# A change to a kernel

A Trainium2 kernel in raw Bass. Each change is traced through the code before it is run; then its result is given, and at the end why.

## The inputs

From the reference program:

~~~python
kernel_name = 'mk_vit_tower_d2_tok_img512_r4_66d335'
~~~

The reference program's inputs, by name, type and shape:

~~~text
x: float32 [8, 32, 32, 29]
L0_tok_W: float32 [29, 128]
L0_attn_Wq: float32 [128, 128]
L0_attn_bq: float32 [128]
L0_attn_Wk: float32 [128, 128]
L0_attn_bk: float32 [128]
L0_attn_Wv: float32 [128, 128]
L0_attn_bv: float32 [128]
L0_attn_Wo: float32 [128, 128]
L0_attn_bo: float32 [128]
L0_attn_gamma: float32 [128]
L0_attn_beta: float32 [128]
L0_ffn_attn_w: float32 [128, 1]
L0_ffn_attn_b: float32 [1]
L0_ffn_gate_w: float32 [128, 8]
L0_ffn_gate_b: float32 [8]
L0_ffn_w1: float32 [8, 128, 512]
L0_ffn_b1: float32 [8, 512]
L0_ffn_w2: float32 [8, 512, 128]
L0_ffn_b2: float32 [8, 128]
L1_attn_W_qkv: float32 [128, 384]
L1_attn_b_qkv: float32 [384]
L1_attn_W_proj: float32 [128, 128]
L1_attn_b_proj: float32 [128]
L1_ffn_Wr: float32 [128, 8]
L1_ffn_W1: float32 [8, 128, 512]
L1_ffn_b1: float32 [8, 512]
L1_ffn_W2: float32 [8, 512, 128]
L1_ffn_b2: float32 [8, 128]
~~~

## The kernel

This version passes the check below. Parts that the changes do not touch are left out, as marked.

~~~python
from contextlib import ExitStack
import concourse.bass as bass
from concourse import mybir
F32 = mybir.dt.float32
F32R = mybir.dt.float32r
BF16 = mybir.dt.bfloat16
I32 = mybir.dt.int32
U32 = mybir.dt.uint32
ALU = mybir.AluOpType
ACT = mybir.ActivationFunctionType
AX = mybir.AxisListType.X
P = 128
EPS = 1e-5
CH = 512
TPC = CH // P
ROW = P + 2
LIMIT = 60.0
class Tally:
    def __init__(self, start, parity=0):
        self.start, self.count, self.parity = start, 0, parity
    def next(self):
        self.count += 1
        return self.start + self.count
    def buffer(self):
        return (self.parity + self.count + 1) % 2
    def ends(self, count):
        assert self.count == count, (self.count, count)
# ... lines 28 to 30 left out
    def sb(self, name, shape, dt=F32):
        return self.ctx.enter_context(self.nc.sbuf_tensor(f"{self.tag}_{name}", shape, dt))
    def ps(self, name, shape):
        return self.ctx.enter_context(self.nc.psum_tensor(f"{self.tag}_{name}", shape, F32))
    def sem(self, name):
        return self.ctx.enter_context(self.nc.semaphore(f"{self.tag}_{name}"))
def split_f32r(nc, eng, hi, lo, src):
    nc.vector.tensor_copy(hi, src)
    eng.drain()
    return nc.vector.tensor_tensor(lo, src, hi.bitcast(F32), ALU.subtract)
def product(nc, out, w_hi, w_lo, x_hi, x_lo, first=True, last=True):
    nc.tensor.matmul(out, w_lo, x_hi, start=first, stop=False)
    nc.tensor.matmul(out, w_hi, x_lo, start=False, stop=False)
    return nc.tensor.matmul(out, w_hi, x_hi, start=False, stop=last)
def normalise(nc, dve, src, dst, stat, mv, veps, rs, var_done, rs_done, n, tiles=TPC):
    for i in range(tiles):
        nc.vector.bn_stats(stat[:, i, :], src(i))
    dve.drain()
    for i in range(tiles):
        nc.vector.bn_aggr(mv[:, i, :], stat[:, i, :])
    dve.drain()
    nc.vector.tensor_scalar(veps[:, :], mv[:, :, 1], EPS, None, ALU.add).then_inc(var_done, 1)
    dve.wait_ge(rs_done, n)
    for i in range(tiles):
        last = nc.vector.tensor_scalar(dst(i), src(i), mv[:, i, 0:1], rs[:, i:i + 1], ALU.subtract, ALU.mult)
    return last
def moments(nc, dve, src, stat, mv, veps, var_done, tiles=TPC):
    for i in range(tiles):
        nc.vector.bn_stats(stat[:, i, :], src(i))
    dve.drain()
    for i in range(tiles):
        nc.vector.bn_aggr(mv[:, i, :], stat[:, i, :])
    dve.drain()
    nc.vector.tensor_scalar(veps[:, :], mv[:, :, 1], EPS, None, ALU.add).then_inc(var_done, 1)
def standardise(nc, src, dst, mv, rs, tiles=TPC):
    for i in range(tiles):
        last = nc.vector.tensor_scalar(dst(i), src(i), mv[:, i, 0:1], rs[:, i:i + 1], ALU.subtract, ALU.mult)
    return last
def embed_and_attend(nc, H, ident, half, mean1, rstd1, score1, ins, B, S, D, NH):
    DH = D // NH
    T = S // P
    KT = NH
    F = ins["xT"].shape[0]
    CPB = S // CH
# ... lines 75 to 99 left out
    with ExitStack() as ctx:
# ... lines 101 to 111 left out
        bcol = c.sb("bcol", [D, 2])
        brow = c.sb("brow", [P, 5, D])
        nT = [c.sb(f"nT{ch}", [D, CH]) for ch in range(CPB)]
        nT_hi, nT_lo = ([c.sb(f"{n}{ch}", [D, CH], F32R) for ch in range(CPB)] for n in ("nT_hi", "nT_lo"))
        qf = [[c.sb(f"{n}f{ch}", [D, CH]) for ch in range(CPB)] for n in "qk"]
        sq = [[c.sb(f"{n}sq{ch}", [D, CH], BF16) for ch in range(CPB)] for n in "qk"]
# ... lines 118 to 134 left out
        dk = [nc.dram_tensor(f"kparts{p}", [D, 2, 2, HALF], F32).ap() for p in range(2)]
        psS = [c.ps(f"psS{p}", [P, 2, CH]) for p in range(NSC)]
        psO, psA = c.ps("psO", [P, CH]), c.ps("psA", [P, CH])
# ... lines 138 to 149 left out
        def rounds(batch):
            for b in range(B):
                batch(b, b % 2, b > 0, b + 1 < B)
# ... lines 153 to 333 left out
            def scores(b, par, u):
                if u >= UNITS:
                    b, par, u = b + 1, 1 - par, u - UNITS
                if u == 0:
                    pe.wait_ge(stack_in, (b + 1) * STACK)
                    pe.wait_ge(guard_in, (b + 1) * GUARD)
                hp, rest = divmod(u, UPP)
                a, kt = divmod(rest, KT)
                for p in range(2):
                    last = nc.tensor.matmul(psS[score_buffer(u)][:, p, :], ks[par][64 * p:64 * p + KG, kt, hp * P:(hp + 1) * P],
                                            queries(par, hp, p, a), start=True, stop=True)
                last.then_inc(qk_done, 1)
# ... lines 346 to 356 left out
            def turn(pair):
                pe.wait_ge(o_evac, pair + 2)
                for i in range(4):
                    last = nc.tensor.transpose(psA[:, i * P:(i + 1) * P], o_sb[:, i * P:(i + 1) * P], ident[:, :])
                last.then_inc(ht_ps, 1)
# ... lines 362 to 366 left out
            def project(pair):
                pe.wait_ge(ctxT_done, pair + 1)
                for p in range(2):
                    last = nc.tensor.matmul(psA[:, p * P:(p + 1) * P], ctxT[:, p, :], w_raw[:, 3, :], start=True, stop=True)
                last.then_inc(op_done, 1)
# ... lines 372 to 612 left out
def rank(nc, dve, out, more, same, p, lower):
    shape = list(more.shape)
    mine, theirs = p.unsqueeze(3).broadcast_to(shape), p.unsqueeze(2).broadcast_to(shape)
    nc.vector.tensor_tensor(more, theirs, mine, ALU.is_gt)
    nc.vector.tensor_tensor(same, theirs, mine, ALU.is_equal)
    dve.drain()
    nc.vector.tensor_tensor(same, same, lower.unsqueeze(1).broadcast_to(shape), ALU.mult)
    dve.drain()
    nc.vector.tensor_tensor(more, more, same, ALU.add)
    dve.drain()
    return nc.vector.tensor_reduce(out, more, AX, ALU.add)
class Items:
    def __init__(self, R, rounds, per_x, per_w):
        self.R, self.rounds, self.per_x, self.per_w = R, rounds, per_x, per_w
# ... lines 627 to 645 left out
def expert_items(nc, c, block, items, ident, rows, raw1, raw2, rawb1, rawb2, out_func, rows_wait, rows_next, weigh,
                 raw1_in, raw2_in, w1_done, w2_done, x_ps, t_ps, NB, D):
    HID = NB * P
    R = items.R
    x_hi, x_lo = ([c.sb(f"{n}{i}", [D, CH], F32R) for i in range(2)] for n in ("x_hi", "x_lo"))
# ... lines 651 to 658 left out
    psX = c.ps("psX", [P, CH])
    psT = c.ps("psT", [P, CH])
    hi_done, x_done, h_ps, g_done, lo_done, y_ps, y_done, t_read = (c.sem(n) for n in "hi_done x_done h_ps g_done lo_done y_ps y_done t_read".split())
# ... lines 662 to 665 left out
        def hidden(it, k, then=None):
# ... lines 667 to 677 left out
        def first_bits(it, k):
            j = items.x_of(it, k)
            act.wait_ge(x_ps, j + 1)
            nc.scalar.activation(x_hi[xb(it, k)][:, :], psX[:, :], ACT.Copy).then_inc(hi_done, 1)
# ... lines 682 to 751 left out
        def split_x(it, k):
            j, b = items.x_of(it, k), xb(it, k)
            dve.wait_ge(hi_done, j + 1)
            nc.vector.tensor_tensor(x_lo[b][:, :], psX[:, :], x_hi[b][:, :].bitcast(F32), ALU.subtract).then_inc(x_done, 1)
# ... lines 756 to 798 left out
    E = ins["w1"].shape[0]
    T = S // P
    NT = B * T
    K = 2
# ... lines 803 to 805 left out
        attn_b, ones = c.sb("attn_b", [P, 1]), c.sb("ones", [P, P])
# ... lines 807 to 813 left out
        lg, pr = c.sb("lg", [B, E]), c.sb("pr", [B, 1, E])
        nmx, sm, rsm = c.sb("nmx", [B, 1]), c.sb("sm", [B, 1]), c.sb("rsm", [B, 1])
        beats, ties, rk = c.sb("beats", [B, 1, E, E]), c.sb("ties", [B, 1, E, E]), c.sb("rk", [B, 1, E])
        lower = c.sb("lower", [P, E, E])
        places = c.sb("places", [P, 2, K, E])
        sel, val = c.sb("sel", [B, K, E]), c.sb("val", [B, K, E])
# ... lines 820 to 822 left out
        psX, psT = c.ps("psX", [P, CH]), c.ps("psT", [P, CH])
        tab_in, mx_done, pool_done, exp_done, gate_out, gate_in, pe_gate, dve_gate = (c.sem(n) for n in (
            "tab_in mx_done pool_done exp_done gate_out gate_in pe_gate dve_gate").split())
# ... lines 826 to 920 left out
def sequence_experts(nc, H, ident, mean1, rstd1, gate, chosen, ins, B, S, D):
    E, _, HID = ins["w1"].shape
    NB = HID // P
    T = S // P
    CPB = S // CH
    K = 2
    assert NB == 4 and CPB == 2
    with ExitStack() as ctx:
# ... lines 929 to 934 left out
        step, f_done, x_ps, t_ps, w1_done, w2_done = (c.sem(n) for n in "step f_done x_ps t_ps w1_done w2_done".split())
# ... lines 936 to 939 left out
        def _(sp):
            def load(b, r, which):
                e = sp.value_load(chosen[0:1, bass.ds(b * K + r, 1)], min_val=0, max_val=E - 1)
                if which == 1:
                    sp.dma_start(raw1[r][:, :], ins["w1"][bass.ds(e, 1), :, :].rearrange("o d h -> d (o h)")).then_inc(raw1_in[r], 16)
                    sp.dma_start(rawb1[r][:, :], ins["b1"][bass.ds(e, 1), :, :].rearrange("o p n -> p (o n)")).then_inc(raw1_in[r], 16)
                else:
                    sp.dma_start(raw2[r][:, :, :], ins["w2"][bass.ds(e, 1), :, :].rearrange("o (n p) d -> p (o n) d", p=P)).then_inc(raw2_in[r], 16)
                    sp.dma_start(rawb2[r][:, :], ins["b2"][bass.ds(e, 1), :].rearrange("o p -> p o")).then_inc(raw2_in[r], 16)
# ... lines 949 to 951 left out
            with sp.Fori(0, B - 1) as b:
                for r in range(K):
                    for which, done in ((1, w1_done), (2, w2_done)):
                        sp.wait_ge(done, b * K + (r + 1))
                        sp.sem_inc(step, 1)
                        load(b + 1, r, which)
        def rows_wait(pe, it, k):
            pe.wait_ge(f_done, items.x_of(it, k) + 1)
        def rows_next(dve, it, k, does):
            if items.new_x((k + 3) % items.R) and does(3):
                b, k = items.at(it, k, 3)
                j, ch = items.x_of(b, k), k // K
                if not (isinstance(j, int) and j == 0):
                    dve.wait_ge(x_ps, j)
# ... lines 966 to 969 left out
                last.then_inc(f_done, 1)
        def weigh(dve, psT, b, k):
            ch, r = divmod(k, K)
            dve.wait_ge(t_ps, b * items.R + (k + 3))
            out = H[:, bass.ds(b * T + ch * TPC, TPC), :]
            return nc.vector.scalar_tensor_tensor(out, psT[:, :].rearrange("p (i d) -> p i d", d=D), gate[:, bass.ds(b, 1), r], out,
                                                  ALU.mult, ALU.add)
        expert_items(nc, c, block, items, ident, lambda it, k: f, raw1, raw2, rawb1, rawb2, ACT.Gelu, rows_wait, rows_next, weigh,
# ... lines 978 to 984 stand in the diff
    T = S // P
    G = SB // SG
    E = ins["Wr"].shape[1]
# ... lines 988 to 993 stand in the diff
        f, xT = [c.sb(f"f{p}", [P, T, D]) for p in range(2)], c.sb("xT", [D, S])
        x_hi, x_lo = c.sb("x_hi", [D, S], F32R), c.sb("x_lo", [D, S], F32R)
        w_qk, w_v, w_proj, w_r = c.sb("w_qk", [D, 2, D]), c.sb("w_v", [D, D]), c.sb("w_proj", [D, D]), c.sb("w_r", [D, E])
# ... lines 997 to 1003 stand in the diff
        qk = [c.sb(n, [D, S]) for n in ("q", "k")]
        v = c.sb("v", [P, G, D])
        mx, sm = c.sb("mx", [P, G]), c.sb("sm", [P, G])
# ... lines 1007 to 1162 stand in the diff
                        last = nc.tensor.matmul(psS[a * SB:(a + 1) * SB, g * SB:(g + 1) * SB], place(qk[0], g * SG + a), place(qk[1], g * SG + a),
                                                start=True, stop=True)
                last.then_inc(s_ps, 1)
            def attend(b):
# ... lines 1167 to 1173 stand in the diff
                    last.then_inc(o_ps, 1)
# ... lines 1175 to 1253 stand in the diff
                nc.vector.reciprocal(sm[:, :], sm[:, :])
# ... lines 1255 to 1340 stand in the diff
    M = B * S // CH
    with ExitStack() as ctx:
        c = Core(nc, ctx, "g1")
        ones = c.sb("ones", [P, P])
        n_f, n_i = c.sb("n_f", [1, 1, E]), c.sb("n_i", [1, E], I32)
        mark, upto = c.sb("mark", [1, E, M]), c.sb("upto", [1, E, E])
        tiles, ends = c.sb("tiles", [1, 1, E]), c.sb("ends", [1, 1, E])
# ... lines 1348 to 1353 left out
        tab_in, ready, n_ps, counted, done, padded = (c.sem(n) for n in "tab_in ready n_ps counted done padded".split())
        with nc.Block() as block:
            @block.sync
            def _(sp):
                for dst, n in ((upto[:, :, :], "upto"), (steps[:, :, :], "steps"), (number[:, :], "number"), (pad_place[:, :, :], "pad_place")):
                    sp.dma_start(dst, ins[n]).then_inc(tab_in, 16)
                sp.wait_ge(done, 1)
                for e in range(E + 1):
                    first = e * STRIDE if e == E else e * STRIDE + sp.value_load(n_i[0:1, e:e + 1], min_val=0, max_val=B * S)
                    sp.dma_start(queue[bass.ds(first, CH), :].rearrange("(p i) c -> p i c", p=P), pad[:, :, :]).then_inc(padded, 16)
                sp.wait_ge(padded, 16 * (E + 1))
# ... lines 1365 to 1371 stand in the diff
                pe.wait_ge(ready, 1)
                nc.tensor.matmul(ps[:, 0:E], ones[:, :], counts[:, :], start=True, stop=True).then_inc(n_ps, 1)
            @block.vector
            def _(dve):
                nc.vector.memset(ones[:, :], 1.0).then_inc(ready, 1)
                nc.vector.memset(pad[:, :, :], 0.0)
                dve.drain()
                dve.wait_ge(tab_in, 16 * 4)
# ... lines 1380 to 1413 left out
def token_experts(nc, queue, result, tile_e, tile_row, ident, ins, B, S, D):
    E, _, HID = ins["W1"].shape
    NB = HID // P
    N = tile_e.shape[1]
    assert NB == 4 and N % 4 == 0
    with ExitStack() as ctx:
# ... lines 1420 to 1424 left out
        rows = [c.sb(f"rows{i}", [P, TPC, ROW]) for i in range(2)]
        meta = [c.sb(f"meta{i}", [P, TPC, 2]) for i in range(4)]
        idx = [c.sb(f"idx{i}", [P, TPC], U32) for i in range(2)]
        out = [c.sb(f"out{i}", [P, TPC, D]) for i in range(2)]
        step, x_ps, t_ps, w1_done, w2_done, meta_done, out_ready, waited = (c.sem(n) for n in "step x_ps t_ps w1_done w2_done meta_done out_ready waited".split())
        raw1_in, raw2_in, rows_in, sent = ([c.sem(f"{n}{i}") for i in range(2)] for n in ("raw1_in", "raw2_in", "rows_in", "sent"))
# ... lines 1431 to 1479 left out
        def weigh(dve, psT, it, k):
# ... lines 1481 to 1485 left out
            last = nc.vector.tensor_tensor(out[k % 2][:, :, :], psT[:, :].rearrange("p (i d) -> p i d", d=D),
# ... lines 1487 to 1492 left out
def add_results(nc, H, result, out, B, S, D):
    T = S // P
    with ExitStack() as ctx:
# ... lines 1496 to 1498 left out
        both, summed, stored = c.sem("both"), c.sem("summed"), c.sem("stored")
        with nc.Block() as block:
            def load(eng, k):
                for b in range(B):
                    rows = result[k * B * S + b * S:k * B * S + (b + 1) * S, :]
                    eng.dma_start(y[b][k][:, :, :], rows.rearrange("(t p) d -> p t d", p=P)).then_inc(y_in[b], 16)
            @block.sync
            def _(sp):
# ... lines 1507 to 1512 left out
            def _(act):
                load(act, 1)
            @block.gpsimd
            def _(pool):
# ... lines 1517 to 1520 left out
            def _(dve):
                for b in range(B):
                    dve.wait_ge(both, b + 1)
                    h = H[:, b * T:(b + 1) * T, :]
                    nc.vector.tensor_tensor(h, h, y[b][0][:, :, :], ALU.add).then_inc(summed, 1)
def tower(nc, ins, out):
    B, S, D, NH = 8, 1024, 128, 8
    nc.disable_value_cache = True
    with ExitStack() as ctx:
        c = Core(nc, ctx, "all")
        H = c.sb("H", [P, B * S // P, D])
        ident = c.sb("ident", [P, P])
        half = c.sb("half", [P, 8])
        mean1, rstd1, score1 = (c.sb(n, [P, B * S // P]) for n in ("mean1", "rstd1", "score1"))
        ld = c.sem("ld")
        with nc.Block() as block:
            @block.sync
            def _(sp):
                sp.dma_start(ident[:, :], ins["ident"]).then_inc(ld, 16)
                sp.wait_ge(ld, 16)
            @block.vector
            def _(dve):
                nc.vector.memset(half[:, :], -0.5)
        embed_and_attend(nc, H, ident, half, mean1, rstd1, score1, ins, B, S, D, NH)
        gate, chosen = c.sb("gate", [P, B, 2]), c.sb("chosen", [1, B * 2], I32)
        sequence_gates(nc, H, mean1, rstd1, score1, gate, chosen, ins, B, S, D)
        sequence_experts(nc, H, ident, mean1, rstd1, gate, chosen, ins, B, S, D)
        E = ins["Wr"].shape[1]
        K = 2
        counts = c.sb("counts", [P, E])
        tiles = -(-(K * B * S // CH + E - 1) // 4) * 4
# ... lines 1552 to 1559 stand in the diff
        token_experts(nc, queue, result, tile_e, tile_row, ident, ins, B, S, D)
        add_results(nc, H, result, out, B, S, D)
def host(inputs):
    import math
    import numpy as np
    g = {k: np.asarray(v) for k, v in inputs.items()}
    b, h, w, f = g["x"].shape
    S, D = h * w, g["L0_tok_W"].shape[1]
    pos = np.arange(2 * S, dtype=np.float32)[:, None]
# ... lines 1569 to 1577 left out
    E, B = 8, b
# ... lines 1579 to 1590 left out
    CH, K = 512, 2
    M, N = b * S // CH, -(-(K * b * S // CH + 7) // 4) * 4
    a["before"] = np.triu(np.ones((128, 128), np.float32), 1)
    a["base"] = np.tile((np.arange(8) * (b * S + CH)).astype(np.float32), (128, 1, 1))
    a["place_of"] = (np.arange(128)[:, None, None] + np.arange(K)[:, None] * b * S + np.arange(b * S // 128) * 128).astype(np.int32)
    a["upto"] = np.tril(np.ones((8, 8), np.float32))[None]
    a["steps"] = (np.arange(M) * CH).astype(np.float32)[None, None]
    a["number"] = np.arange(N).astype(np.float32)[None]
    a["pad_place"] = np.tile((K * b * S + np.arange(128)).astype(np.int32)[:, None, None], (1, 4, 1))
# ... lines 1600 to 1605 stand in the diff
def kernel(**inputs):
    import numpy as np
    import concourse.bacc as bacc
    from concourse.bass_utils import run_bass_kernel_spmd
    arrays = host(inputs)
    shape = inputs["x"].shape
    S, D = shape[1] * shape[2], inputs["L0_tok_W"].shape[1]
    nc = bacc.Bacc("TRN2", target_bir_lowering=False, num_devices=1)
    ins = {n: nc.dram_tensor(n, a.shape, mybir.dt.from_np(a.dtype), kind="ExternalInput").ap() for n, a in arrays.items()}
# ... lines 1615 to 1618 left out
~~~

## The check

Each version is built for the chip and then run in the instruction-level simulator with its race detector on. The run must end, and the outputs must be finite and agree with the reference within bounds. A version can fail by a data race, a semaphore race, a deadlock, NaN or inf, wrong values, a read of memory that it has not written, or a refusal by the build. The simulator fills memory that was never written with NaN and refuses most reads of bytes that still belong to an earlier tile.

## Change 1, to the kernel above

~~~diff
--- before.py
+++ after.py
@@ -978,7 +978,7 @@
                      raw1_in, raw2_in, w1_done, w2_done, x_ps, t_ps, NB, D)
 def send_rows(pool, queue, rows, idx, k, T, sent):
     for t in range(T):
-        pool.indirect_dma_start(queue, bass.IndirectOffsetOnAxis(ap=idx[:, k, t:t + 1], axis=0), rows[:, t, :], None).then_inc(sent, 16)
+        pool.indirect_dma_start(queue, bass.IndirectOffsetOnAxis(ap=idx[:, k, t:t + 1], axis=0), rows[:, k, t, :], None).then_inc(sent, 16)
 def block_attention(nc, H, queue, counts, row, idx, sent, ident, half, ins, B, S, D):
     SB = 32
     SG = P // SB
@@ -988,6 +988,8 @@
     CPB = S // CH
     K = 2
     SCALE = float(D // 8) ** -0.5
+    NROW = len(row)
+    HIDE = -3.0e38
     assert S == SB * SB and G == T and CPB == 2
     with ExitStack() as ctx:
         c = Core(nc, ctx, "a1")
@@ -997,7 +999,8 @@
         w_hi, w_lo = c.sb("w_hi", [D, 2, D], F32R), c.sb("w_lo", [D, 2, D], F32R)
         bcol = c.sb("bcol", [D, 3])
         brow, ones = c.sb("brow", [1, CH]), c.sb("ones", [1, P])
-        lower = c.sb("lower", [P, E, E])
+        b_hi, b_lo, ones_r = c.sb("b_hi", [1, CH], F32R), c.sb("b_lo", [1, CH], F32R), c.sb("ones_r", [1, P], F32R)
+        rev = c.sb("rev", [P, 1, E])
         before, all_ones = c.sb("before", [P, P]), c.sb("all_ones", [P, P])
         base = c.sb("base", [P, 1, E])
         place_of = c.sb("place_of", [P, K, B * T], I32)
@@ -1007,156 +1010,169 @@
         sc, pr = c.sb("sc", [P, G, SB]), c.sb("pr", [P, G, SB])
         diag = c.sb("diag", [P, G, P])
         oT, zT = c.sb("oT", [D, S]), c.sb("zT", [D, S])
-        both, sel, pos, vals = (c.sb(n, [P, T, E]) for n in ("both", "sel", "pos", "vals"))
-        slot, newc = c.sb("slot", [P, T]), c.sb("newc", [P, E])
-        stat, mv = c.sb("stat", [P, T, 6]), c.sb("mv", [P, T, 2])
-        veps, rs = c.sb("veps", [P, T]), c.sb("rs", [P, T])
-        lg, el = c.sb("lg", [P, T, E]), c.sb("el", [P, T, E])
-        beats, ties = c.sb("beats", [P, T, E, E]), c.sb("ties", [P, T, E, E])
-        rk, gm, gs = c.sb("rk", [P, T, E]), c.sb("gm", [P, T]), c.sb("gs", [P, T])
+        sel, vals = c.sb("sel", [P, K, T, E]), c.sb("vals", [P, K, T, E])
+        same, left, pos, both = (c.sb(n, [P, T, E]) for n in ("same", "left", "pos", "both"))
+        top, first_, gap, ex, den = c.sb("top", [P, K, T]), c.sb("first", [P, K, T]), c.sb("gap", [P, T]), c.sb("ex", [P, T]), c.sb("den", [P, T])
+        slot, newc = c.sb("slot", [P, K, T]), c.sb("newc", [P, E])
+        norm_x, norm_z = ((c.sb(f"stat_{n}", [P, T, 6]), c.sb(f"mv_{n}", [P, T, 2]), c.sb(f"veps_{n}", [P, T]), c.sb(f"rs_{n}", [P, T]))
+                          for n in "xz")
         psX = [c.ps(f"psX{i}", [P, CH]) for i in range(2)]
         psQ = [c.ps(f"psQ{i}", [P, CH]) for i in range(2)]
         psO = [c.ps(f"psO{i}", [P, CH]) for i in range(2)]
         psS, psR = c.ps("psS", [P, CH]), c.ps("psR", [P, CH])
         SC, TE = G * SB, T * E
-        (w_in, ready, var_done, rs_done, f_done, x_ps, hi_done, x_done, qk_ps, qk_done, v_ps, v_done, s_ps, sub_done, exp_done,
-         diag_done, o_ps, o_done, p_ps, h_done, zn_done, z_ps, z_done, l_ps, lsub_done, lexp_done, row_done, sel_done, pos_ps, slot_done, waited) = (c.sem(n) for n in (
-            "w_in ready var_done rs_done f_done x_ps hi_done x_done qk_ps qk_done v_ps v_done s_ps sub_done exp_done "
-            "diag_done o_ps o_done p_ps h_done zn_done z_ps z_done l_ps lsub_done lexp_done row_done sel_done pos_ps slot_done waited").split())
-        def rounds(eng, iteration):
-            iteration(0, 0, False, True, True)
-            iteration(1, 1, True, True, True)
-            with eng.Fori(1, B // 2 - 1) as it:
-                for i in range(2):
-                    iteration(it * 2 + i, i, True, True, True)
-            iteration(B - 2, 0, True, True, False)
-            iteration(B - 1, 1, True, False, False)
-        def roots_before(b):
-            return 2 + b * 2 if not isinstance(b, int) or b < B - 1 else 2 + (B - 2) * 2 + 1
+        (w_in, cleared, ready, var_x, root_x, var_z, root_z, f_done, x_ps, hi_done, x_done, xt_done, qk_ps, qk_done, v_ps, v_done, s_ps,
+         sub_done, exp_done, diag_done, o_ps, o_done, p_ps, h_done, zn_done, z_ps, z_done, l_ps, gap_done, ex_done, row_done, sel_done,
+         pos_ps, slot_done) = (c.sem(n) for n in (
+            "w_in cleared ready var_x root_x var_z root_z f_done x_ps hi_done x_done xt_done qk_ps qk_done v_ps v_done s_ps "
+            "sub_done exp_done diag_done o_ps o_done p_ps h_done zn_done z_ps z_done l_ps gap_done ex_done row_done sel_done "
+            "pos_ps slot_done").split())
+        W_IN = 16 * 10
         block = ctx.enter_context(nc.Block())
         @block.sync
         def _(sp):
             for dst, n in ((w_qk[:, :, :], "Wqk"), (w_v[:, :], "Wv1"), (w_proj[:, :], "Wproj"), (w_r[:, :], "Wr"),
-                           (bcol[:, :], "b_qkv"), (lower[:, :, :], "lower"), (before[:, :], "before"), (base[:, :, :], "base"),
+                           (bcol[:, :], "b_qkv"), (rev[:, :, :], "rev"), (before[:, :], "before"), (base[:, :, :], "base"),
                            (place_of[:, :, :], "place_of")):
                 sp.dma_start(dst, ins[n]).then_inc(w_in, 16)
             sp.dma_start(brow[:, :].rearrange("o (i d) -> o i d", d=D),
                          ins["b_proj"].rearrange("(o i d) -> o i d", o=1, i=1).broadcast_to([1, TPC, D])).then_inc(w_in, 16)
         @block.gpsimd
         def _(pool):
-            def root(n):
-                pool.wait_ge(var_done, n)
-                nc.gpsimd.tensor_tensor(rs[:, :], veps[:, :], half[:, 0:T], ALU.pow).then_inc(rs_done, 1)
-            def send(n, par, k):
+            def root(norm, var, root_, n):
+                pool.wait_ge(var, n + 1)
+                nc.gpsimd.tensor_tensor(norm[3][:, :], norm[2][:, :], half[:, 0:T], ALU.pow).then_inc(root_, 1)
+            def send(n, lo, hi):
                 pool.wait_ge(slot_done, n + 1)
                 pool.wait_ge(row_done, n + 1)
-                pool.sem_inc(waited, 1)
-                send_rows(pool, queue, row[par][k], idx[par], k, T, sent)
-            def iteration(b, par, z, one, two):
-                sends = not isinstance(b, int) or b >= 2
-                n = roots_before(b)
-                for i in range(2 if two else 1):
-                    if sends and two:
-                        send(b - 2, par, i)
-                    elif sends and not two and i == 0:
-                        send(b - 2, par, 0)
-                        send(b - 2, par, 1)
-                    root(n + (i + 1))
-            for i in range(2):
-                root(i + 1)
-            rounds(pool, iteration)
-            for k in range(K):
-                send(B - 2, 0, k)
+                for i in range(lo, hi):
+                    k, t = divmod(i, T)
+                    pool.indirect_dma_start(queue, bass.IndirectOffsetOnAxis(ap=idx[n % NROW][:, k, t:t + 1], axis=0),
+                                            row[n % NROW][:, k, t, :], None).then_inc(sent, 16)
+            nc.gpsimd.memset(diag[:, :, :], 0.0)
+            nc.gpsimd.memset(all_ones[:, :], 1.0)
+            nc.gpsimd.memset(counts[:, :], 0.0)
+            pool.drain()
+            pool.sem_inc(cleared, 1)
+            root(norm_x, var_x, root_x, 0)
+            root(norm_x, var_x, root_x, 1)
+            for b in range(B):
+                if b >= 2:
+                    send(b - 2, 0, 3)
+                if b + 2 < B:
+                    root(norm_x, var_x, root_x, b + 2)
+                if b >= 2:
+                    send(b - 2, 3, 12)
+                root(norm_z, var_z, root_z, b)
+                if b >= 2:
+                    send(b - 2, 12, 2 * T)
+            send(B - 2, 0, 2 * T)
         @block.scalar
         def _(act):
-            def copy_z(n):
-                if not (isinstance(n, int) and n == 0):
+            def first_bits(n, ch):
+                nc.scalar.activation(x_hi[:, ch * CH:(ch + 1) * CH], xT[:, ch * CH:(ch + 1) * CH], ACT.Copy).then_inc(hi_done, 1)
+            def places(n, ch):
+                act.wait_ge(x_ps, n * CPB + (ch + 1))
+                nc.scalar.activation(xT[:, :].rearrange("d (s i) -> d i s", i=SB)[:, ch * SB // 2:(ch + 1) * SB // 2, :],
+                                     psX[ch][:, :].rearrange("d (i s) -> d i s", s=SB), ACT.Copy).then_inc(xt_done, 1)
+            def copy_z(n, ch):
+                if n and ch == 0:
                     act.wait_ge(l_ps, n)
-                for ch in range(CPB):
-                    act.wait_ge(z_ps, n * CPB + (ch + 1))
-                    nc.scalar.activation(zT[:, ch * CH:(ch + 1) * CH], psX[ch][:, :], ACT.Copy).then_inc(z_done, 1)
-            def copy_x(n):
-                if not (isinstance(n, int) and n == 0):
-                    act.wait_ge(v_ps, n * 2)
-                for ch in range(CPB):
-                    act.wait_ge(x_ps, n * CPB + (ch + 1))
-                    nc.scalar.activation(xT[:, :].rearrange("d (s i) -> d i s", i=SB)[:, ch * SB // 2:(ch + 1) * SB // 2, :],
-                                         psX[ch][:, :].rearrange("d (i s) -> d i s", s=SB), ACT.Copy)
-                    nc.scalar.activation(x_hi[:, ch * CH:(ch + 1) * CH], psX[ch][:, :], ACT.Copy).then_inc(hi_done, 1)
-            def project_read(n):
-                if not (isinstance(n, int) and n == 0):
+                act.wait_ge(z_ps, n * CPB + (ch + 1))
+                nc.scalar.activation(zT[:, ch * CH:(ch + 1) * CH], psQ[ch][:, :], ACT.Copy).then_inc(z_done, 1)
+            def copy_rows(n):
+                act.wait_ge(zn_done, n + 1)
+                nc.scalar.activation(row[n % NROW][:, 1, :, 0:D], row[n % NROW][:, 0, :, 0:D], ACT.Copy).then_inc(row_done, 1)
+            def queries_keys(n, ch):
+                if n and ch == 0:
                     act.wait_ge(s_ps, n)
-                for m in range(4):
-                    act.wait_ge(qk_ps, n * 4 + (m + 1))
-                    ch, i = divmod(m, 2)
-                    nc.scalar.activation(qk[i][:, ch * CH:(ch + 1) * CH], psQ[m % 2][:, :], ACT.Identity, bias=bcol[:, i:i + 1]).then_inc(qk_done, 1)
-                act.wait_ge(o_ps, n * 2 + 1)
+                for i in range(2):
+                    act.wait_ge(qk_ps, n * 4 + (2 * ch + i + 1))
+                    nc.scalar.activation(qk[i][:, ch * CH:(ch + 1) * CH], psQ[i][:, :], ACT.Identity, bias=bcol[:, i:i + 1]).then_inc(qk_done, 1)
+            def values(n):
                 for h in range(2):
                     act.wait_ge(v_ps, n * 2 + (h + 1))
                     nc.scalar.activation(v[:, h * TPC:(h + 1) * TPC, :], psX[h][:, :].rearrange("p (i d) -> p i d", d=D), ACT.Copy).then_inc(v_done, 1)
+            def attended(b):
+                tokens = oT[:, :].rearrange("d (i s) -> d s i", s=SB)
+                if b:
+                    act.wait_ge(p_ps, b * 2)
+                for h in range(2):
+                    act.wait_ge(o_ps, b * 2 + (h + 1))
+                    nc.scalar.activation(tokens[:, h * SB // 2:(h + 1) * SB // 2, :], psO[h][:, :].rearrange("d (s i) -> d s i", i=SB),
+                                         ACT.Identity, bias=bcol[:, 2:3]).then_inc(o_done, 1)
             def route_exp(n):
-                act.wait_ge(lsub_done, n + 1)
-                nc.scalar.activation(el[:, :, :], lg[:, :, :], ACT.Exp).then_inc(lexp_done, 1)
-            def iteration(b, par, z, one, two):
+                act.wait_ge(gap_done, n + 1)
+                nc.scalar.activation(ex[:, :], gap[:, :], ACT.Exp).then_inc(ex_done, 1)
+            act.wait_ge(w_in, W_IN)
+            for ch in range(CPB):
+                places(0, ch)
+            act.drain()
+            for ch in range(CPB):
+                first_bits(0, ch)
+            for ch in range(CPB):
+                queries_keys(0, ch)
+            values(0)
+            for b in range(B):
+                if b + 1 < B:
+                    places(b + 1, 0)
                 act.wait_ge(sub_done, b + 1)
                 nc.scalar.activation(pr[:, :, :], sc[:, :, :], ACT.Exp, scale=SCALE).then_inc(exp_done, 1)
-                if z:
-                    copy_z(b - 1)
-                tokens = oT[:, :].rearrange("d (i s) -> d s i", s=SB)
-                act.wait_ge(p_ps, b * 2 + 1)
-                for h in range(2):
-                    act.wait_ge(o_ps, b * 2 + (h + 2))
-                    nc.scalar.activation(tokens[:, h * SB // 2:(h + 1) * SB // 2, :], psO[h][:, :].rearrange("d (s i) -> d s i", i=SB), ACT.Identity, bias=bcol[:, 2:3]).then_inc(o_done, 1)
-                if one:
-                    copy_x(b + 1)
-                    project_read(b + 1)
-                if z:
+                if b + 1 < B:
+                    places(b + 1, 1)
+                    act.drain()
+                    for ch in range(CPB):
+                        first_bits(b + 1, ch)
+                if b:
+                    for ch in range(CPB):
+                        copy_z(b - 1, ch)
+                if b:
+                    copy_rows(b - 1)
+                attended(b)
+                if b:
                     route_exp(b - 1)
-                copy_rows(b, par)
-            def copy_rows(n, par):
-                act.wait_ge(zn_done, n + 1)
-                nc.scalar.activation(row[par][1][:, :, 0:D], row[par][0][:, :, 0:D], ACT.Copy).then_inc(row_done, 1)
-            act.wait_ge(w_in, 16 * 10)
-            copy_x(0)
-            project_read(0)
-            rounds(act, iteration)
-            copy_z(B - 1)
+                if b + 1 < B:
+                    for ch in range(CPB):
+                        queries_keys(b + 1, ch)
+                    values(b + 1)
+            for ch in range(CPB):
+                copy_z(B - 1, ch)
+            copy_rows(B - 1)
             route_exp(B - 1)
         @block.tensor
         def _(pe):
-            def turn(n, par, free):
+            def turn(n):
                 pe.wait_ge(f_done, n + 1)
                 for ch in range(CPB):
-                    if free is not None:
-                        pe.wait_ge(free[0], free[1] + ch)
+                    if n:
+                        pe.wait_ge(v_done, (n - 1) * 2 + (ch + 1))
                     for i in range(TPC):
-                        last = nc.tensor.transpose(psX[ch][:, i * P:(i + 1) * P], f[par][:, ch * TPC + i, :], ident[:, :])
+                        last = nc.tensor.transpose(psX[ch][:, i * P:(i + 1) * P], f[n % 2][:, ch * TPC + i, :], ident[:, :])
                     last.then_inc(x_ps, 1)
-            def turn_z(n, par):
+            def turn_z(n):
                 pe.wait_ge(zn_done, n + 1)
                 for ch in range(CPB):
                     for i in range(TPC):
-                        last = nc.tensor.transpose(psX[ch][:, i * P:(i + 1) * P], row[par][0][:, ch * TPC + i, 0:D], ident[:, :])
+                        last = nc.tensor.transpose(psQ[ch][:, i * P:(i + 1) * P], row[n % NROW][:, 0, ch * TPC + i, 0:D], ident[:, :])
                     last.then_inc(z_ps, 1)
-            def project(n):
-                first = isinstance(n, int) and n == 0
-                for m in range(4):
-                    ch, i = divmod(m, 2)
-                    pe.wait_ge(x_done, n * CPB + (ch + 1))
-                    if not first or m >= 2:
-                        pe.wait_ge(qk_done, n * 4 + (m - 1))
-                    cols = slice(ch * CH, (ch + 1) * CH)
-                    product(nc, psQ[m % 2][:, :], w_hi[:, i, :], w_lo[:, i, :], x_hi[:, cols], x_lo[:, cols]).then_inc(qk_ps, 1)
+            def project(n, ch):
+                pe.wait_ge(x_done, n * CPB + (ch + 1))
+                cols = slice(ch * CH, (ch + 1) * CH)
+                for i in range(2):
+                    if ch:
+                        pe.wait_ge(qk_done, n * 4 + (i + 1))
+                    product(nc, psQ[i][:, :], w_hi[:, i, :], w_lo[:, i, :], x_hi[:, cols], x_lo[:, cols]).then_inc(qk_ps, 1)
             def place(src, s):
-                return src[:, :].rearrange("d (i s) -> d s i", s=SB)[:, s, :]
+                return src[:, s * SB:(s + 1) * SB]
             def values(n):
+                pe.wait_ge(xt_done, n * CPB + CPB)
                 for g in range(G):
                     last = nc.tensor.matmul(psX[g // TPC][:, g % TPC * D:(g % TPC + 1) * D], xT[:, g * P:(g + 1) * P], w_v[:, :], start=True, stop=True)
                     if g % TPC == TPC - 1:
                         last.then_inc(v_ps, 1)
             def scores(n):
                 pe.wait_ge(qk_done, n * 4 + 4)
-                if not (isinstance(n, int) and n == 0):
+                if n:
                     pe.wait_ge(sub_done, n)
                 for g in range(G):
                     for a in range(SG):
@@ -1167,7 +1183,8 @@
                 pe.wait_ge(diag_done, b + 1)
                 pe.wait_ge(v_done, b * 2 + 2)
                 for h in range(2):
-                    pe.wait_ge(h_done, b * 2 + (h + 1))
+                    if b:
+                        pe.wait_ge(h_done, (b - 1) * 2 + (h + 1))
                     for i in range(TPC):
                         g = h * TPC + i
                         last = nc.tensor.matmul(psO[h][:, i * P:(i + 1) * P], v[:, g, :], diag[:, g, :], start=True, stop=True)
@@ -1175,79 +1192,81 @@
             def output(b):
                 pe.wait_ge(o_done, b * 2 + 2)
                 for h in range(2):
-                    nc.tensor.matmul(psO[h][:, :], ones[:, :], brow[:, :], start=True, stop=False)
+                    nc.tensor.matmul(psO[h][:, :], ones_r[:, :], b_lo[:, :], start=True, stop=False)
+                    nc.tensor.matmul(psO[h][:, :], ones_r[:, :], b_hi[:, :], start=False, stop=False)
                     for i in range(TPC):
                         t = h * TPC + i
                         last = nc.tensor.matmul(psO[h][:, i * P:(i + 1) * P], oT[:, t * P:(t + 1) * P], w_proj[:, :], start=False, stop=(i == TPC - 1))
                     last.then_inc(p_ps, 1)
             def logits(n):
                 pe.wait_ge(z_done, (n + 1) * CPB)
-                if not (isinstance(n, int) and n == 0):
-                    pe.wait_ge(slot_done, n)
+                if n:
+                    pe.wait_ge(sel_done, n)
                 for t in range(T):
                     last = nc.tensor.matmul(psR[:, t * E:(t + 1) * E], zT[:, t * P:(t + 1) * P], w_r[:, :], start=True, stop=True)
                 last.then_inc(l_ps, 1)
             def positions(n):
                 pe.wait_ge(sel_done, n + 1)
+                if n:
+                    pe.wait_ge(slot_done, n)
                 nc.tensor.matmul(psR[:, TE:2 * TE], before[:, :], both[:, :, :], start=True, stop=False)
                 nc.tensor.matmul(psR[:, TE:2 * TE], all_ones[:, :], counts[:, :].unsqueeze(1).broadcast_to([P, T, E]), start=False, stop=False)
                 for d in range(1, T):
                     last = nc.tensor.matmul(psR[:, TE + d * E:2 * TE], all_ones[:, :], both[:, 0:T - d, :], start=False, stop=(d == T - 1))
                 last.then_inc(pos_ps, 1)
-            def iteration(b, par, z, one, two):
-                if z:
-                    pe.wait_ge(v_done, b * 2 + 2)
-                    turn_z(b - 1, 1 - par)
+            pe.wait_ge(ready, 1)
+            pe.wait_ge(cleared, 1)
+            turn(0)
+            for ch in range(CPB):
+                project(0, ch)
+            values(0)
+            scores(0)
+            for b in range(B):
+                if b + 1 < B:
+                    turn(b + 1)
+                if b:
+                    turn_z(b - 1)
+                    logits(b - 1)
                 attend(b)
-                if z:
-                    logits(b - 1)
-                if one:
-                    turn(b + 1, 1 - par, (z_done, b * CPB - (CPB - 1)) if z else (v_done, 1))
+                if b + 1 < B:
+                    project(b + 1, 0)
                 output(b)
-                if one:
-                    project(b + 1)
-                if z:
+                if b:
                     positions(b - 1)
-                if one:
+                if b + 1 < B:
+                    project(b + 1, 1)
                     values(b + 1)
                     scores(b + 1)
-            pe.sem_inc(o_ps, 1)
-            pe.sem_inc(p_ps, 1)
-            pe.wait_ge(ready, 1)
-            turn(0, 0, None)
-            project(0)
-            values(0)
-            scores(0)
-            rounds(pe, iteration)
-            pe.wait_ge(z_done, (B - 1) * CPB)
-            turn_z(B - 1, 1)
+            turn_z(B - 1)
             logits(B - 1)
             positions(B - 1)
         @block.vector
         def _(dve):
-            norms = Tally(0)
-            def normal(n, dst, done, turns):
-                normalise(nc, dve, lambda i: H[:, bass.ds(n * T + i, 1), :], dst, stat, mv, veps, rs, var_done, rs_done,
-                          turns.next(), T).then_inc(done, 1)
-            def normal_x(n, par, turns):
-                normal(n, lambda i: f[par][:, i:i + 1, :], f_done, turns)
-            def normal_z(n, par, turns):
-                if not isinstance(n, int) or n >= 2:
-                    dve.wait_ge(sent, (n - 1) * (16 * K * T))
-                normal(n, lambda i: row[par][0][:, i:i + 1, 0:D], zn_done, turns)
+            def tile(n, i):
+                return H[:, bass.ds(n * T + i, 1), :]
+            def moments_of(n, norm, var):
+                stat, mv, veps, _ = norm
+                moments(nc, dve, lambda i: tile(n, i), stat, mv, veps, var, T)
+            def apply_x(n):
+                dve.wait_ge(root_x, n + 1)
+                standardise(nc, lambda i: tile(n, i), lambda i: f[n % 2][:, i:i + 1, :], norm_x[1], norm_x[3], T).then_inc(f_done, 1)
+            def apply_z(n):
+                dve.wait_ge(root_z, n + 1)
+                if n >= NROW:
+                    dve.wait_ge(sent, (n - NROW + 1) * (16 * K * T))
+                standardise(nc, lambda i: tile(n, i), lambda i: row[n % NROW][:, 0, i:i + 1, 0:D], norm_z[1], norm_z[3], T).then_inc(zn_done, 1)
             def split_x(n):
-                if not (isinstance(n, int) and n == 0):
-                    dve.wait_ge(v_ps, n * 2)
                 for ch in range(CPB):
                     cols = slice(ch * CH, (ch + 1) * CH)
                     dve.wait_ge(hi_done, n * CPB + (ch + 1))
-                    nc.vector.tensor_tensor(x_lo[:, cols], psX[ch][:, :], x_hi[:, cols].bitcast(F32), ALU.subtract).then_inc(x_done, 1)
-            def attention(b):
+                    nc.vector.tensor_tensor(x_lo[:, cols], xT[:, cols], x_hi[:, cols].bitcast(F32), ALU.subtract).then_inc(x_done, 1)
+            def shift(b):
                 s = psS[:, 0:SC].rearrange("p (g j) -> p g j", j=SB)
                 dve.wait_ge(s_ps, b + 1)
                 nc.vector.tensor_reduce(mx[:, :], s, AX, ALU.max)
                 dve.drain()
                 nc.vector.tensor_tensor(sc[:, :, :], s, mx[:, :].unsqueeze(2).broadcast_to([P, G, SB]), ALU.subtract).then_inc(sub_done, 1)
+            def weights(b):
                 dve.wait_ge(exp_done, b + 1)
                 nc.vector.tensor_reduce(sm[:, :], pr[:, :, :], AX, ALU.add)
                 dve.drain()
@@ -1255,86 +1274,91 @@
                 dve.drain()
                 nc.vector.tensor_tensor(pr[:, :, :], pr[:, :, :], sm[:, :].unsqueeze(2).broadcast_to([P, G, SB]), ALU.mult)
                 dve.drain()
-                dve.wait_ge(o_ps, b * 2 + 1)
+                if b:
+                    dve.wait_ge(o_ps, b * 2)
                 for a in range(SG):
                     rows = slice(a * SB, (a + 1) * SB)
                     last = nc.vector.transpose(diag[rows, :, rows], pr[rows, :, :])
                 last.then_inc(diag_done, 1)
             def add(b):
                 for h in range(2):
-                    dve.wait_ge(p_ps, b * 2 + (h + 2))
+                    dve.wait_ge(p_ps, b * 2 + (h + 1))
                     out = H[:, bass.ds(b * T + h * TPC, TPC), :]
                     nc.vector.tensor_tensor(out, out, psO[h][:, :].rearrange("p (i d) -> p i d", d=D), ALU.add).then_inc(h_done, 1)
+                dve.drain()
             def choose(n):
+                whole = [P, T, E]
+                order = rev[:, :, :].broadcast_to(whole)
+                lg = psR[:, 0:TE].rearrange("p (t e) -> p t e", e=E)
                 dve.wait_ge(l_ps, n + 1)
-                whole = [P, T, E]
-                nc.vector.tensor_copy(lg[:, :, :], psR[:, 0:TE].rearrange("p (t e) -> p t e", e=E))
-                dve.drain()
-                rank(nc, dve, rk[:, :, :], beats[:, :, :, :], ties[:, :, :, :], lg[:, :, :], lower[:, :, :])
-                nc.vector.tensor_reduce(gm[:, :], lg[:, :, :], AX, ALU.max)
-                dve.drain()
-                nc.vector.tensor_tensor(lg[:, :, :], lg[:, :, :], gm[:, :].unsqueeze(2).broadcast_to(whole), ALU.subtract).then_inc(lsub_done, 1)
-                nc.vector.tensor_scalar(both[:, :, :], rk[:, :, :], 2.0, None, ALU.is_lt).then_inc(sel_done, 1)
+                for k, src in ((0, lg), (1, left[:, :, :])):
+                    nc.vector.tensor_reduce(top[:, k, :], src, AX, ALU.max)
+                    dve.drain()
+                    nc.vector.tensor_tensor(same[:, :, :], src, top[:, k, :].unsqueeze(2).broadcast_to(whole), ALU.is_equal)
+                    dve.drain()
+                    nc.vector.tensor_tensor(same[:, :, :], same[:, :, :], order, ALU.mult)
+                    dve.drain()
+                    nc.vector.tensor_reduce(first_[:, k, :], same[:, :, :], AX, ALU.max)
+                    dve.drain()
+                    nc.vector.tensor_tensor(sel[:, k, :, :], order, first_[:, k, :].unsqueeze(2).broadcast_to(whole), ALU.is_equal)
+                    dve.drain()
+                    if k == 0:
+                        nc.vector.scalar_tensor_tensor(left[:, :, :], sel[:, 0, :, :], HIDE, lg, ALU.mult, ALU.add)
+                        dve.drain()
+                nc.vector.tensor_tensor(both[:, :, :], sel[:, 0, :, :], sel[:, 1, :, :], ALU.add).then_inc(sel_done, 1)
+                nc.vector.tensor_tensor(gap[:, :], top[:, 1, :], top[:, 0, :], ALU.subtract).then_inc(gap_done, 1)
                 dve.drain()
                 nc.vector.tensor_reduce(newc[:, :], both[:, :, :].rearrange("p t e -> p e t"), AX, ALU.add)
-            def route(n, par):
-                whole = [P, T, E]
-                dve.wait_ge(lexp_done, n + 1)
-                nc.vector.tensor_tensor(el[:, :, :], el[:, :, :], both[:, :, :], ALU.mult)
-                dve.drain()
-                nc.vector.tensor_reduce(gs[:, :], el[:, :, :], AX, ALU.add)
-                dve.drain()
-                nc.vector.reciprocal(gs[:, :], gs[:, :])
-                dve.drain()
-                nc.vector.tensor_tensor(el[:, :, :], el[:, :, :], gs[:, :].unsqueeze(2).broadcast_to(whole), ALU.mult)
+            def route(n):
+                r = row[n % NROW]
+                dve.wait_ge(ex_done, n + 1)
+                nc.vector.tensor_scalar(den[:, :], ex[:, :], 1.0, None, ALU.add)
                 dve.wait_ge(pos_ps, n + 1)
                 nc.vector.tensor_tensor(pos[:, :, :], psR[:, TE:2 * TE].rearrange("p (t e) -> p t e", e=E),
-                                        base[:, :, :].broadcast_to(whole), ALU.add)
+                                        base[:, :, :].broadcast_to([P, T, E]), ALU.add)
+                dve.drain()
+                nc.vector.reciprocal(r[:, 0, :, D + 1:D + 2], den[:, :].unsqueeze(2))
+                nc.vector.tensor_tensor(vals[:, :, :, :], sel[:, :, :, :], pos[:, :, :].unsqueeze(1).broadcast_to([P, K, T, E]), ALU.mult)
+                dve.drain()
+                nc.vector.tensor_tensor(r[:, 1, :, D + 1:D + 2], ex[:, :].unsqueeze(2), r[:, 0, :, D + 1:D + 2], ALU.mult)
+                nc.vector.tensor_reduce(slot[:, :, :], vals[:, :, :, :], AX, ALU.add)
+                nc.vector.tensor_copy(r[:, :, :, D:D + 1].bitcast(I32), place_of[:, :, n * T:(n + 1) * T].unsqueeze(3))
                 nc.vector.tensor_tensor(counts[:, :], counts[:, :], newc[:, :], ALU.add)
-                for k in range(K):
-                    dve.drain()
-                    nc.vector.tensor_scalar(sel[:, :, :], rk[:, :, :], float(k), None, ALU.is_equal)
-                    dve.drain()
-                    nc.vector.tensor_tensor(vals[:, :, :], sel[:, :, :], pos[:, :, :], ALU.mult)
-                    dve.drain()
-                    nc.vector.tensor_reduce(slot[:, :], vals[:, :, :], AX, ALU.add)
-                    dve.drain()
-                    nc.vector.tensor_copy(idx[par][:, k, :], slot[:, :])
-                    nc.vector.tensor_tensor(vals[:, :, :], sel[:, :, :], el[:, :, :], ALU.mult)
-                    dve.drain()
-                    nc.vector.tensor_reduce(row[par][k][:, :, D + 1:D + 2], vals[:, :, :], AX, ALU.add)
-                    nc.vector.tensor_copy(row[par][k][:, :, D:D + 1].bitcast(I32), place_of[:, k, bass.ds(n * T, T)].unsqueeze(2))
+                dve.drain()
+                nc.vector.tensor_copy(idx[n % NROW][:, :, :], slot[:, :, :])
                 dve.drain()
                 dve.sem_inc(slot_done, 1)
-            def iteration(b, par, z, one, two):
-                turns = Tally(roots_before(b))
-                attention(b)
-                if two:
-                    normal_x(b + 2, par, turns)
-                if one:
+            moments_of(0, norm_x, var_x)
+            nc.vector.memset(ones[:, :], 1.0)
+            dve.drain()
+            nc.vector.tensor_copy(ones_r[:, :], ones[:, :])
+            dve.wait_ge(w_in, W_IN)
+            split_f32r(nc, dve, b_hi[:, :], b_lo[:, :], brow[:, :])
+            split_f32r(nc, dve, w_hi[:, :, :], w_lo[:, :, :], w_qk[:, :, :]).then_inc(ready, 1)
+            apply_x(0)
+            dve.drain()
+            moments_of(1, norm_x, var_x)
+            split_x(0)
+            apply_x(1)
+            dve.wait_ge(cleared, 1)
+            for b in range(B):
+                shift(b)
+                if b + 2 < B:
+                    moments_of(b + 2, norm_x, var_x)
+                weights(b)
+                if b + 1 < B:
                     split_x(b + 1)
-                if z:
+                if b:
                     choose(b - 1)
+                if b + 2 < B:
+                    apply_x(b + 2)
                 add(b)
-                dve.drain()
-                normal_z(b, par, turns)
-                if z:
-                    route(b - 1, 1 - par)
-                turns.ends(2 if two else 1)
-            dve.sem_inc(h_done, 2)
-            nc.vector.memset(diag[:, :, :], 0.0)
-            nc.vector.memset(ones[:, :], 1.0)
-            nc.vector.memset(all_ones[:, :], 1.0)
-            nc.vector.memset(counts[:, :], 0.0)
-            dve.wait_ge(w_in, 16 * 10)
-            split_f32r(nc, dve, w_hi[:, :, :], w_lo[:, :, :], w_qk[:, :, :]).then_inc(ready, 1)
-            turns = Tally(0)
-            normal_x(0, 0, turns)
-            split_x(0)
-            normal_x(1, 1, turns)
-            rounds(dve, iteration)
+                moments_of(b, norm_z, var_z)
+                if b:
+                    route(b - 1)
+                apply_z(b)
             choose(B - 1)
-            route(B - 1, 1)
+            route(B - 1)
 def plan_tiles(nc, queue, counts, row, idx, sent, tile_e, tile_row, ins, E, B, S, D):
     STRIDE = B * S + CH
     N = tile_e.shape[1]
@@ -1365,7 +1389,7 @@
             @block.gpsimd
             def _(pool):
                 for k in range(2):
-                    send_rows(pool, queue, row[1][k], idx[1], k, S // P, sent)
+                    send_rows(pool, queue, row[(B - 1) % len(row)], idx[(B - 1) % len(row)], k, S // P, sent)
                 pool.wait_ge(sent, B * 16 * 2 * (S // P))
             @block.tensor
             def _(pe):
@@ -1552,8 +1576,8 @@
         tile_e, tile_row = c.sb("tile_e", [1, tiles], I32), c.sb("tile_row", [1, tiles], I32)
         queue = nc.dram_tensor("queue", [E * (B * S + CH) + CH, ROW], F32).ap()
         result = nc.dram_tensor("result", [K * B * S, D], F32).ap()
-        row = [[c.sb(f"row{p}{k}", [P, S // P, ROW]) for k in range(K)] for p in range(2)]
-        idx = [c.sb(f"idx{p}", [P, K, S // P], U32) for p in range(2)]
+        row = [c.sb(f"row{p}", [P, K, S // P, ROW]) for p in range(3)]
+        idx = [c.sb(f"idx{p}", [P, K, S // P], U32) for p in range(3)]
         sent = c.sem("sent")
         block_attention(nc, H, queue, counts, row, idx, sent, ident, half, ins, B, S, D)
         plan_tiles(nc, queue, counts, row, idx, sent, tile_e, tile_row, ins, E, B, S, D)
@@ -1600,6 +1624,7 @@
     T = S // 128
     a["own"] = np.tile((np.arange(B * T)[:, None] // T == np.arange(B)).astype(np.float32), (128, 1, 1))
     a["lower"] = np.tile(np.tril(np.ones((E, E), np.float32), -1), (128, 1, 1))
+    a["rev"] = np.tile((E - np.arange(E)).astype(np.float32), (128, 1, 1))
     r, e = np.meshgrid(np.arange(2), np.arange(E), indexing="ij")
     a["places"] = np.tile(np.stack([r, e]).astype(np.float32), (128, 1, 1, 1))
     return {k: np.ascontiguousarray(v) for k, v in a.items()}
~~~

### Trace

1. The diff in order.
   - `send_rows` indexes `rows[:, k, t, :]`.
   - `block_attention` gains `NROW`, `HIDE`, `b_hi/b_lo/ones_r`, `rev`, separate `norm_x`/`norm_z` sets and new routing tiles. `beats/ties/lg/el/rk` go.
   - The semaphore list is renewed and loops are unrolled over b = 0..7.
   - Pool does the memsets of `diag`, `all_ones` and `counts`, the roots and the sends. ACT builds `x_hi` from `xT`. PE uses psQ for z and `place` is contiguous.
   - DVE splits its moments from its applies, and `choose` and `route` are rewritten.
   - `row`/`idx` become rings of 3. `plan_tiles` sends `row[(B-1) % 3]`, and the host gains `rev`.

2. Layout of queries and keys. `places` writes `xT` permuted, (i s) to (s i). `first_bits` and `split_x` read that `xT`, so q and k come out s-major. `src[:, s*SB:(s+1)*SB]` then picks token group s, as the old strided view did. `values` also uses the s-major `xT`. Consistent.

3. Can `xT` be overwritten by `places(1,0)` while DVE still reads it for `split_x(0)`? `project(0,1)` waits x_done 2, PE then issues `values(0)`, and ACT's `values(0)` waits v_ps 2 before `places(1,0)`. Both reads are finished by then. For `x_hi`/`x_lo`, ACT has waited qk_ps 4 before `first_bits(1)`, and DVE's `split_x(1)` waits hi_done 3, so project(0) is over.

4. psX. `turn(1)` waits v_done 1 and 2, the ACT reads of values(0). `values(n)` waits xt_done 2n+2, so both `places` reads are over. DVE no longer touches psX.

5. psQ. `turn_z(b-1)` follows `scores(b)`, which waited qk_done 4b+4, so ACT has read psQ. `project(b+1,0)` follows `logits(b-1)`, which waits z_done 2b, the two copies out of psQ. `project(b+1,1)` waits qk_done 4(b+1)+i+1. The bank is free at each write.

6. psO with the initial increments gone. At b=0 there is no wait, and psO is unused. At b=1, `attend` waits h_done 1 and 2 from add(0); `weights(1)` waits o_ps 2; `attended(1)` waits p_ps 2 and o_ps 3, 4; `add(1)` waits p_ps 3, 4. At b=7 these are h_done 13, 14, o_ps 14 and p_ps 15, 16. Each block adds two, so the counts fit.

7. psR. `logits(b-1)` clears bits over the bank; is `route(b-2)` still reading columns 64:128? `turn_z(b-1)` waits zn_done b, and `apply_z(b-1)` comes after `route(b-2)` with its drains on DVE. `positions(n)` waits sel_done n+1, raised after all PSUM reads of `choose(n)`, since `gap` reads only `top`. `slot_done` n covers `counts`. `both` is rewritten only after `route` waited pos_ps.

8. Routing mathematics. `same * order` followed by max picks the largest rev, hence the lowest index on a tie, matching the old rank. Adding -3e38 to the winner keeps it finite and drops it for k=1. The weights 1/(1+ex) and ex/(1+ex) are the two-way softmax. Each read after write inside `choose` and `route` has a drain between. Each new DVE instruction has at most one PSUM tensor input.

9. Moments. `norm_x` values for b+2 are written after `apply_x(b+1)`, and Pool overwrites `rs` only after the new var increment, behind drains. z has its own tiles. `add` ends in a drain before `moments_of(b, norm_z)`.

10. Startup. Pool drains, then increments `cleared`; PE and DVE wait for it before `diag`, `all_ones` or `counts` are used. `ready` follows the splits of `brow` and `w_qk` and the write of `ones_r`. `ones_r` and `b_lo` are both float32r, and the later fp32 matmuls add into the same open group, whose first has start=True.

11. Deadlock, middle trip b=3. PE `turn(4)` needs f_done 5 (DVE trip 2). `turn_z(2)` needs zn_done 3 (DVE end of trip 2), which needed pos_ps 2 (PE trip 2). ACT reaches copy_z(2) after x_ps 10, already issued by `turn(4)`. Pool's `send(1)` needs slot_done 2 and row_done 2, both from trip 2. No cycle appears. At the last trip Pool sends 5, then 6, and `plan_tiles` sends 7 from slot 1; the total is 8*256 as waited.

12. Space. `row` grows by 8320 bytes and the bias tiles by about 4.6 KB; `beats` and `ties` free 4096. H is 32 KB, rows 25 KB and the rest about 50 KB, far under 208 KiB. PSUM holds eight banks.

13. Ring reuse. `apply_z(n)` for n ≥ 3 runs `dve.wait_ge(sent, (n - NROW + 1) * (16 * K * T))`. At n=3 that is 256: the sixteen DMAs of batch 0. Which DMAs may have been issued by then? Pool at b=2 issues send(0) in full. At b=3 it issues send(1,0,3), root_x, send(1,3,12), then root_z(3). DVE has just waited root_z 4, so twelve DMAs of batch 1 are issued too: 28 DMAs, up to 448 increments, all on the one semaphore `sent`.

14. Can increments of batch 1 meet the wait for 256 while a DMA of batch 0 is outstanding? No line makes Pool wait for `sent` between sends. The Trainium skill's DMA page says each DMA counts to 16 over engines that finish independently, and warns that with two DMAs in flight on one semaphore a later one's early completions can fill the count. Issue on one Pool queue is not completion order. So 256 may mean fifteen DMAs of batch 0 plus parts of batch 1, while `standardise` overwrites `row[0]`.

15. Did the old code have this? It waited (n-1)*256 with sends 0..n-2 issued and nothing more possible until slot_done n. At n=3, 512 was exactly all 32 DMAs, so every one had landed. The new threshold lies below the number issued: 256 of 448 at n=3, 1280 of 1472 at n=7. The exactness is lost.

16. Weighing. Everything else closes. The wait in `apply_z` can be met by different increments, on every trip from n=3, and the overwrite of `row[n % 3]` hangs on it. Early sends usually finish long before, so values would probably come out right; the failure rests on the race detector not treating one Pool queue's completions as ordered. The forecast is a semaphore race on `sent`, with a real chance of passing if the detector credits queue order.

Verdict before the run: it fails with a semaphore race (chance of passing: 42 in 100).

### Result

The version failed with a semaphore race.

~~~text
SemaphoreRace: DVE (I-15761) waits for semaphore $174 all_sent >= 256, which can be met by Pool (I-13567) (incremented it to 16), Pool (I-13570) (incremented it to 32), Pool (I-13573) (incremented it to 48), Pool (I-13580) (incremented it to 64), Pool (I-13583) (incremented it to 80), Pool (I-13586) (incremented it to 96), Pool (I-13589) (incremented it to 112), Pool (I-13592) (incremented it to 128), Pool (I-13595) (incremented it to 144), Pool (I-13598) (incremented it to 160), Pool (I-13601) (incremented it to 176), Pool (I-13604) (incremented it to 192), Pool (I-13611) (incremented it to 208), Pool (I-13614) (incremented it to 224), Pool (I-13617) (incremented it to 240), Pool (I-13620) (incremented it to 256) and also by Pool (I-13631) (incremented it to 304), Pool (I-13638) (incremented it to 320), Pool (I-13641) (incremented it to 336), Pool (I-13644) (incremented it to 352), Pool
~~~

## Trying a fix

Steps 13 to 15 found it. DVE (I-15761) is `apply_z(3)` waiting `all_sent >= 256`; the sixteen Pool increments to 16 through 256 are batch 0, and the later ones printed, 304 to 352, belong to batch 1. The message is cut after 352. Each ring slot needs its own semaphore.

~~~diff
--- before.py
+++ after.py
@@ -1049,5 +1049,5 @@
                     k, t = divmod(i, T)
                     pool.indirect_dma_start(queue, bass.IndirectOffsetOnAxis(ap=idx[n % NROW][:, k, t:t + 1], axis=0),
-                                            row[n % NROW][:, k, t, :], None).then_inc(sent, 16)
+                                            row[n % NROW][:, k, t, :], None).then_inc(sent[n % NROW], 16)
             nc.gpsimd.memset(diag[:, :, :], 0.0)
             nc.gpsimd.memset(all_ones[:, :], 1.0)
@@ -1254,5 +1254,5 @@
                 dve.wait_ge(root_z, n + 1)
                 if n >= NROW:
-                    dve.wait_ge(sent, (n - NROW + 1) * (16 * K * T))
+                    dve.wait_ge(sent[n % NROW], (n // NROW) * (16 * K * T))
                 standardise(nc, lambda i: tile(n, i), lambda i: row[n % NROW][:, 0, i:i + 1, 0:D], norm_z[1], norm_z[3], T).then_inc(zn_done, 1)
             def split_x(n):
@@ -1390,6 +1390,7 @@
             def _(pool):
                 for k in range(2):
-                    send_rows(pool, queue, row[(B - 1) % len(row)], idx[(B - 1) % len(row)], k, S // P, sent)
-                pool.wait_ge(sent, B * 16 * 2 * (S // P))
+                    send_rows(pool, queue, row[(B - 1) % len(row)], idx[(B - 1) % len(row)], k, S // P, sent[(B - 1) % len(row)])
+                for p in range(len(row)):
+                    pool.wait_ge(sent[p], len(range(p, B, len(row))) * 16 * 2 * (S // P))
             @block.tensor
             def _(pe):
@@ -1579,5 +1580,5 @@
         row = [c.sb(f"row{p}", [P, K, S // P, ROW]) for p in range(3)]
         idx = [c.sb(f"idx{p}", [P, K, S // P], U32) for p in range(3)]
-        sent = c.sem("sent")
+        sent = [c.sem(f"sent{p}") for p in range(3)]
         block_attention(nc, H, queue, counts, row, idx, sent, ident, half, ins, B, S, D)
         plan_tiles(nc, queue, counts, row, idx, sent, tile_e, tile_row, ins, E, B, S, D)
~~~

At `apply_z(n)` the slot's semaphore has only batches n-3, n-6 behind it: batch n is sent after `slot_done`, which follows this wait. The thresholds 256 and 512 are therefore exact. The final waits are 768, 768 and 512, eight batches in all. Two more semaphores should fit. A left-out use of `sent`, or a second race hidden by this early stop, remains possible, but the other orderings recount cleanly, so a pass is likely. Chance of passing: 84 in 100.

The patched version passed the check.

The run confirms that separate semaphores per slot remove the race, in the simulator only, not on a chip. The patch cures the fault: each wait names every increment its slot can have received. It keeps the ring of three and the early sends, and uses two more semaphores. "Each ring slot needs its own semaphore" is too strong: by the rule, Pool waiting for one batch before sending the next would also do, at the price of overlap, because later increments are then ordered after the counted ones. That was not run. The `plan_tiles` hunk was not tested alone.

## Why change 1 failed

The rule, from the skill page on DMA, is that one DMA's increment of 16 is made of separate engine completions, so those of later DMAs in flight on the same semaphore can fill a lower count. Before the change, `(n - 1) * (16 * K * T)` was every send issued by then, since the next needed `slot_done` n.

By that rule a chip could be harmed too: `standardise` could overwrite `row[0]` while a send still reads it. Not run.

The trace in hindsight. The forecast was right. Steps 13 to 15 decided it. Step 13 is false in one point: it gives 28 DMAs and 448 as the most that may have been issued, but they are the least. Pool can run on past `root_z`, to 35 DMAs (560) at n=3 and to 112 (1792) at n=7, where no root stands between `root_z(7)` and `send(B - 2, 0, 2 * T)`. The figures of step 15 are minimums in the same way. The larger counts only strengthen the forecast. Step 12 is also low in one estimate: beside H and the rows, the printed tiles of `block_attention` come to about 60 KB, not 50 KB, which is still far under 208 KiB.

The result settles the doubt left in step 16: in judging this wait on `sent`, the checker does not count the increments of one Pool queue's DMAs as ordered. The pass of the patched version supports the closings of steps 2 to 12 in the simulator, since the lines they rest on are unchanged in it, except that the final total of step 11 is now waited for slot by slot.

To carry over. When a buffer ring is deepened and its reuse wait on a shared DMA semaphore is lowered to match, compare the threshold with the sum of all increments that can have been issued by then. If it is smaller, a later transfer can meet the wait, unless its increment is ordered after the increments that the wait counts.
